# A change to a kernel

A Trainium2 kernel in Tile for eight cores. Each change is traced through the code before it is run; then its result is given, and at the end why.

## The inputs

From the reference program:

~~~python
kernel_name = 'mk_conv_seq_d2_conv_nchw64_1021e3'
~~~

The reference program's inputs, by name, type and shape, before any split over the cores:

~~~text
x: bfloat16 [16, 64, 64, 64]
L0_conv_conv_w1: bfloat16 [64, 64, 3, 3]
L0_conv_conv_b1: bfloat16 [64]
L0_conv_conv_w2: bfloat16 [64, 64, 3, 3]
L0_conv_conv_b2: bfloat16 [64]
L0_conv_in_proj_w: bfloat16 [64, 256]
L0_conv_conv1d_w: bfloat16 [128, 1, 4]
L0_conv_conv1d_b: bfloat16 [128]
L0_conv_x_proj_w: bfloat16 [128, 36]
L0_conv_dt_proj_w: bfloat16 [4, 128]
L0_conv_dt_proj_b: bfloat16 [128]
L0_conv_A_log: bfloat16 [128, 16]
L0_conv_D: bfloat16 [128]
L0_conv_out_proj_w: bfloat16 [128, 64]
L1_conv_w_cam: bfloat16 [64, 64]
L1_conv_w_q: bfloat16 [32, 64]
L1_conv_w_k: bfloat16 [32, 64]
L1_conv_w_v: bfloat16 [64, 64]
L1_conv_w_bn: bfloat16 [64, 128]
~~~

## The kernel

This version passes the check below.

~~~python
import concourse.bass as bass
import concourse.tile as tile
from concourse import mybir
from concourse.masks import make_identity
F32 = mybir.dt.float32
I32 = mybir.dt.int32
BF = mybir.dt.bfloat16
AF = mybir.ActivationFunctionType
ALU = mybir.AluOpType
AX = mybir.AxisListType
T = 1024
CHUNKS = (((0, 1024), (1024, 1024), (2048, 1024), (3072, 1024)),
          ((0, 1024), (1024, 1024), (2048, 1024), (3072, 512), (3584, 512)))
NS = 16
PIECES = (((0, 8),), ((0, 4), (4, 7), (7, 8)))
def input_shard_spec():
    return {"x": (("core_a", "core_b", "hbm"), None, None, None)}
def kernel(tc, ins, outs):
    nc = tc.nc
    out = outs[0]
    with tc.sbuf_pool(name="sb", bufs=1) as sb, tc.psum_pool(name="ps", bufs=1) as ps:
        K(tc, nc, ins, out, sb, ps).run()
class Im:
    pass
class InOrder:
    def __init__(self, tc, eng):
        self.tc, self.eng = tc, eng
    def __getattr__(self, name):
        f = getattr(self.eng, name)
        def g(*a, **k):
            return self.tc.keep_in_program_order(f(*a, **k))
        return g
class Engines:
    def __init__(self, tc, nc):
        self.dram_tensor = nc.dram_tensor
        for e in ("tensor", "vector", "scalar", "gpsimd", "sync"):
            setattr(self, e, InOrder(tc, getattr(nc, e)))
class K:
    def __init__(self, tc, nc, ins, out, sb, ps):
        self.tc, self.nc, self.ins, self.out, self.sb, self.ps = tc, Engines(tc, nc), ins, out, sb, ps
        self.raw = nc
        self.pw = {k[8:]: v for k, v in ins.items() if k.startswith("L0_conv_")}
        self.aw = {k[8:]: v for k, v in ins.items() if k.startswith("L1_conv_")}
        self.n = 0
    def t(self, shape, dt, tag, bufs=1):
        self.n += 1
        return self.sb.tile(shape, dt, name=f"{tag}_{self.n}", tag=tag, bufs=bufs)
    def big(self):
        self.n += 1
        return self.ps.tile([128, 1024], F32, name=f"big_{self.n}", tag="big", bufs=2)
    def yb(self):
        self.n += 1
        return self.ps.tile([128, 1024], F32, name=f"y_{self.n}", tag="y", bufs=1)
    def mm(self, shape=(128, 512), dt=F32):
        self.n += 1
        return self.ps.tile(list(shape), dt, name=f"m_{self.n}", tag="m", bufs=1)
    def av(self):
        self.n += 1
        return self.ps.tile([128, 512], F32, name=f"av_{self.n}", tag="av", bufs=1)
    def job(self, pe, evac, eng="v", first=True):
        self.mq[0 if first else 1].append((pe, evac, eng))
    def job_evac(self, eng="va"):
        if self.mp is not None and self.mp[2] in eng:
            ev, x, _ = self.mp
            self.mp = None
            ev(x)
            return True
        return False
    def job_start(self):
        if self.mp is None:
            for q in self.mq:
                if q:
                    pe, ev, e = q.pop(0)
                    self.mp = (ev, pe(), e)
                    return
    def later(self, d, f):
        assert d > 0
        self.misc.setdefault(self.hs + d, []).append(f)
    def run_misc(self):
        for f in self.misc.pop(self.hs, []):
            f()
        self.job_evac()
    def run(self):
        self.misc, self.hs = {}, 0
        self.hold, self.inflight = False, 0
        self.tail, self.sends, self.copies = False, [], []
        self.mq, self.mp = ([], []), None
        self.groups, self.units, self.cur_av, self.acc_ev = [], [], None, None
        self.t_dve = self.t_act = 0.0
        self.weights()
        self.conv_alloc()
        self.conv_weights(1)
        self.conv1(0, 16, True)
        self.conv1(16, 17, True)
        self.conv_weights(2)
        self.scan_weights()
        self.conv2(0, 16, True)
        im = [self.setup_image(0), self.setup_image(1)]
        self.pre([(im[0], 0)], [])
        steps = [(i, c, k) for i in range(2) for c in range(len(CHUNKS[i])) for k in range(NS // 2)]
        N = len(steps)
        def at(st, f):
            self.misc.setdefault(2 * st, []).append(f)
        at(-3, lambda: self.conv1(17, 33))
        at(-2, self.attn_weights)
        at(-1, lambda: self.conv2(16, 32))
        at(1, lambda: self.conv1(33, 49))
        at(3, lambda: self.pre([(im[0], 1)], [(im[0], 0), (im[0], 1)]))
        at(4, lambda: self.conv2(32, 48))
        at(5, lambda: self.conv1(49, 64))
        at(6, lambda: self.conv2(48, 64))
        at(8, lambda: self.pre([(im[0], 2), (im[1], 2)], [(im[0], 2), (im[1], 2)]))
        at(15, lambda: self.pre([(im[0], 3), (im[1], 3)], [(im[0], 3), (im[1], 3)]))
        at(19, lambda: self.pre([(im[1], 0), (im[1], 1)], [(im[1], 0), (im[1], 1)]))
        self.S = {}
        for s in range(-3, N + 2):
            if s + 3 < N:
                i, c, k = steps[s + 3]
                self.loads(s + 3, im[i], c, k)
            if 0 <= s + 2 < N:
                self.da(s + 2)
            for d in (1, 2):
                if 0 <= s + d < N and (s + d) % 4 == 3 == 2 * d - 1 or 0 <= s + d < N and d == 1 and (s + d) % 4 != 3:
                    self.dbu(s + d)
            for m in range(2):
                self.hs = 2 * s + m
                if 0 <= s < N:
                    self.scan1(s, m)
                self.run_misc()
                if 0 <= s < N:
                    f = self.S[s].n / T
                    self.fill((3.0 if s < 46 else 3.8) * f, 1.04 * f)
                self.job_start()
                while self.sends:
                    self.sends.pop(0)()
            if 0 <= s < N:
                self.hc(s)
            if 2 <= s <= N + 1:
                self.sums(s - 2)
                i, c, k = steps[s - 2]
                if k == NS // 2 - 1:
                    self.later(2, lambda i=i, c=c: self.post(im[i], c))
        for f in self.copies:
            f()
        self.tail = True
        while self.misc or self.work() or self.mp or any(self.mq):
            self.hs += 1
            self.run_misc()
            if self.work():
                self.unit()
            self.job_start()
            while self.sends:
                self.sends.pop(0)()
    def fill(self, dve, act):
        self.t_dve += dve
        self.t_act += act
        while self.work() and self.t_act + 0.9 <= self.t_dve:
            self.unit()
            self.t_act += 0.9
            if not self.job_evac("a"):
                self.job_start()
        if not self.work():
            self.t_act = max(self.t_act, self.t_dve)
    def weights(self):
        nc, t, pw, aw = self.nc, self.t, self.pw, self.aw
        self.xin = t([128, 64, 64], BF, "vT", 2)
        xf = self.ins["x"].rearrange("b c h w -> (b c) h w")
        self.wb, self.cw, self.cb, self.cbs = [], [], [], []
        for k in (1, 2):
            wb = t([128, 128, 9], BF, "h", 4)
            nc.vector.memset(wb[0:64, 64:128, :], 0.0)
            nc.vector.memset(wb[64:128, 0:64, :], 0.0)
            b0 = t([128, 1], BF, f"cb{k}b")
            self.wb.append((wb, b0))
        def conv_dma(k):
            wb, b0 = self.wb[k - 1]
            for im in range(2):
                (nc.scalar, nc.sync)[im].dma_start(
                    out=wb[64 * im:64 * im + 64, 64 * im:64 * im + 64, :].rearrange("p a b -> p (a b)"),
                    in_=pw[f"conv_w{k}"].rearrange("o i a b -> o (i a b)"))
            for im in range(2):
                nc.scalar.dma_start(out=b0[64 * im:64 * im + 64, :], in_=pw[f"conv_b{k}"][:].unsqueeze(1))
        conv_dma(1)
        nc.sync.dma_start(out=self.xin[:, 0:18, :], in_=xf[:, 0:18, :])
        conv_dma(2)
        D = self.D = {}
        def load(name, shape):
            if name not in D:
                D[name] = t(shape, BF, *{"c1": ("fw", 2), "wj": ("res", 2)}.get(name, (name,)))
            return nc.sync.dma_start
        for im in range(2):
            load("win", [128, 256])(out=D["win"][64 * im:64 * im + 64, :], in_=pw["in_proj_w"][:, :])
        load("xp", [128, 36])(out=D["xp"][:], in_=pw["x_proj_w"][:, :])
        load("dtw", [4, 128])(out=D["dtw"][:], in_=pw["dt_proj_w"][:, :])
        load("c1", [128, 128, 4])(out=D["c1"][:].rearrange("p d j -> p (d j)"),
             in_=pw["conv1d_w"].rearrange("d a j -> (d a j)").unsqueeze(0).broadcast_to([128, 512]))
        for name in ("conv1d_b", "dt_proj_b", "D"):
            load(name, [128, 1])(out=D[name][:], in_=pw[name][:].unsqueeze(1))
        alv = pw["A_log"].rearrange("(g d) n -> n d g", d=8)
        for n in range(NS):
            load("al", [128, NS])(out=D["al"][8 * n:8 * n + 8, :], in_=alv[n])
        for r0, r1 in ((18, 34), (34, 64)):
            nc.sync.dma_start(out=self.xin[:, r0:r1, :], in_=xf[:, r0:r1, :])
        load("wq", [32, 64])(out=D["wq"][:], in_=aw["w_q"][:, :])
        load("wk", [32, 64])(out=D["wk"][:], in_=aw["w_k"][:, :])
        load("wcam", [64, 64])(out=D["wcam"][:], in_=aw["w_cam"][:, :])
        load("wbn", [64, 128])(out=D["wbn"][:], in_=aw["w_bn"][:, :])
        load("wv", [128, 64])(out=D["wv"][64:128, :], in_=aw["w_v"][:, :])
        for im in range(2):
            load("wo", [128, 2, 64])(out=D["wo"][:, im, :], in_=pw["out_proj_w"][:, :])
        self.wo = D["wo"]
        idf = t([128, 128], F32, "idf")
        make_identity(self.raw, idf[:])
        idb = t([128, 128], BF, "idb")
        nc.vector.tensor_copy(idb[:], idf[:])
        self.idf, self.idb = idf, idb
    def conv_weights(self, k):
        nc, t = self.nc, self.t
        wb, b0 = self.wb[k - 1]
        wt = t([128, 9, 128], BF, f"cwt{k}")
        for n0, n1, tag in ((0, 5, "m"), (5, 9, "av")):
            p = self.ps.tile([128, 5, 128], BF, name=f"cwp{k}{n0}", tag=tag, bufs=1)
            for j in range(n0, n1):
                self.nc.tensor.transpose(p[:, j - n0, :], wb[:, :, j], self.idb[:])
            nc.vector.tensor_copy(wt[:, n0:n1, :], p[:, 0:n1 - n0, :])
        self.cw.append(wt)
        b1 = t([128, 1], F32, f"cb{k}f")
        nc.vector.tensor_copy(b1[:], b0[:])
        b2 = t([128, 1], F32, f"cb{k}s")
        nc.vector.tensor_scalar(b2[:], b1[:], 0.01, None, ALU.mult)
        self.cbs.append(b2)
        self.cb.append(b1)
    def scan_weights(self):
        nc, t, D = self.nc, self.t, self.D
        idf, idb = self.idf, self.idb
        self.win, self.xp = D["win"], D["xp"]
        p = self.mm((4, 128), BF)
        nc.tensor.transpose(p[:], self.xp[:, 0:4], idb[:])
        xpT = t([4, 128], BF, "xpT")
        nc.vector.tensor_copy(xpT[:], p[:])
        p = self.mm((128, 128))
        nc.tensor.matmul(p[:], xpT[:], D["dtw"][:], start=True, stop=True)
        self.wdt = t([128, 128], BF, "wdt")
        nc.vector.tensor_copy(self.wdt[:], p[:])
        wj = t([128, 4, 128], BF, "res", 2)
        for j in range(4):
            nc.vector.tensor_tensor(wj[:, j, :], self.win[:, 0:128], D["c1"][:, :, j], ALU.mult)
        self.wj = wj
        def vec(key):
            b1 = t([128, 1], F32, key + "f")
            nc.vector.tensor_copy(b1[:], D[key][:])
            return b1
        self.c1b = vec("conv1d_b")
        self.dtb = vec("dt_proj_b")
        Dv = vec("D")
        self.diagD = t([128, 128], BF, "diagD")
        nc.vector.tensor_scalar(self.diagD[:], idf[:], Dv[:], None, ALU.mult)
        i8 = t([128, 8], F32, "i8")
        nc.vector.tensor_reduce(i8[:], idf[:].rearrange("p (n d) -> p d n", d=8), axis=AX.X, op=ALU.add)
        self.sel = t([128, 4, 32], BF, "sel")
        nc.vector.memset(self.sel[:], 0.0)
        for r in range(4):
            nc.vector.tensor_copy(self.sel[:, r, 8 * r:8 * r + 8], i8[:])
        alf = t([128, NS], F32, "alf")
        nc.vector.tensor_scalar(alf[:], D["al"][:], 85.0, None, ALU.min)
        ae = t([128, NS], F32, "ae")
        nc.scalar.activation(ae[:], alf[:], AF.Exp)
        self.A = t([128, NS], F32, "A")
        nc.vector.tensor_scalar(self.A[:], ae[:], -1.0, None, ALU.mult)
    def attn_weights(self):
        nc, t, D = self.nc, self.t, self.D
        idf, idb = self.idf, self.idb
        p = self.mm((64, 64))
        nc.tensor.matmul(p[:], D["wq"][:], D["wk"][:], start=True, stop=True)
        self.gT = t([64, 2, 64], BF, "gT")
        nc.vector.tensor_copy(self.gT[:, 0, :], p[:])
        nc.vector.tensor_copy(self.gT[:, 1, :], p[:])
        ga = t([64, 64], F32, "gabs")
        g1 = t([64, 1], F32, "g1")
        nc.scalar.activation(ga[:], p[:], AF.Abs, accum_out=g1[:])
        p = self.mm((64, 64))
        nc.tensor.transpose(p[:], ga[:], idf[0:64, 0:64])
        g2 = t([64, 1], F32, "g2")
        nc.vector.tensor_reduce(g2[:], p[:], axis=AX.X, op=ALU.add)
        g3 = t([64, 1], F32, "g3")
        nc.vector.tensor_scalar(g3[:], g1[:], g2[:], 0.5, ALU.add, ALU.mult)
        self.gb = t([64, 128], F32, "gb")
        nc.vector.tensor_copy(self.gb[:], g3[:].to_broadcast([64, 128]))
        self.wvc = t([64, 128], BF, "wvc")
        p = self.mm((64, 64), BF)
        nc.tensor.transpose(p[:], D["wcam"][:], idb[0:64, 0:64])
        nc.vector.tensor_copy(self.wvc[:, 64:128], p[:])
        p = self.mm((128, 64), BF)
        nc.tensor.transpose(p[:], D["wbn"][:], idb[0:64, 0:64])
        self.wbnT = t([128, 64], BF, "wbnT")
        nc.vector.tensor_copy(self.wbnT[:], p[:])
        p = self.mm((64, 64))
        nc.tensor.matmul(p[:], D["wv"][64:128, :], self.wbnT[64:128, :], start=True, stop=True)
        nc.vector.tensor_copy(self.wvc[:, 0:64], p[:])
    def conv_alloc(self):
        self.y1 = self.t([128, 64, 64], BF, "vT", 2)
        self.y2 = self.t([128, 64, 64], BF, "xk", 2)
    def conv1(self, r0, r1, first=False):
        self.conv(self.xin, self.y1, 0, r0, r1, first)
    def conv2(self, r0, r1, first=False):
        self.conv(self.y1, self.y2, 1, r0, r1, first)
    def conv(self, src, dst, k, row0, row1, first):
        nc, t = self.nc, self.t
        taps = [(1, 1)] + [(a, b) for a in range(3) for b in range(3) if (a, b) != (1, 1)]
        p = self.big()
        for r0 in range(row0, row1, 8):
            r1 = min(r0 + 8, row1)
            off = 64 * (r0 - row0)
            po = p[:, off:off + 64 * (r1 - r0)].rearrange("p (r w) -> p r w", w=64)
            for q, (dy, dx) in enumerate(taps):
                lo = max(r0, 1 - dy)
                hi = min(r1, 65 - dy)
                wl, wh = max(0, 1 - dx), min(64, 65 - dx)
                self.nc.tensor.matmul(
                    po[:, lo - r0:hi - r0, wl:wh], self.cw[k][:, dy * 3 + dx, :],
                    src[:, lo + dy - 1:hi + dy - 1, wl + dx - 1:wh + dx - 1],
                    start=(q == 0), stop=(q == 8))
        if first:
            self.conv_evac(dst, k, row0, row1, p, first)
        else:
            self.later(1, lambda: self.conv_evac(dst, k, row0, row1, p, first))
    def conv_evac(self, dst, k, row0, row1, p, first):
        nc = self.nc
        x = p[:, 0:64 * (row1 - row0)]
        y = dst[:, row0:row1, :].rearrange("p r w -> p (r w)")
        if first:
            lo = self.t([128, T], F32, "qp", 2)
            nc.scalar.activation(lo[:, 0:64 * (row1 - row0)], x, AF.Identity, bias=self.cbs[k][:], scale=0.01)
            nc.vector.scalar_tensor_tensor(y, x, self.cb[k][:], lo[:, 0:64 * (row1 - row0)], ALU.add, ALU.max)
        else:
            nc.scalar.activation(y, x, AF.Identity, bias=self.cb[k][:])
            z = self.t([128, T], BF, "x1", 1)[:, 0:64 * (row1 - row0)]
            nc.vector.tensor_scalar(z, y, 0.01, None, ALU.mult)
            nc.vector.tensor_tensor(y, y, z, ALU.max)
            self.t_act += 1.0
    def setup_image(self, i):
        t = self.t
        im = Im()
        im.i = i
        im.u, im.zs, im.dr, im.acc = {}, {}, {}, {}
        im.xk = None
        im.carry = t([128, NS], BF, "carry", 2)
        im.xm = im.res = im.mc = None
        im.done, im.stored, im.mine = [], [], {}
        return im
    def pre(self, us_of, zs_of):
        nc, t = self.nc, self.t
        H = (slice(0, 512), slice(512, 1024))
        us = {}
        self.flush()
        def store(im, name, c, src, rows, eng=nc.scalar):
            d = nc.dram_tensor(f"{name}_{im.i}_{c}", [rows, T], BF)
            eng.dma_start(out=d[:, :], in_=src[:])
            im.dr.setdefault(c, {})[name] = d
        def project(group, w, taps):
            ps = [self.big() for _ in group]
            for q in range(2):
                for n, j in enumerate(taps):
                    for (im, c), p in zip(group, ps):
                        pt = slice(64 * im.i, 64 * im.i + 64)
                        y = self.y2[pt].rearrange("p r w -> p (r w)")
                        s0 = c * T + 512 * q
                        sh = 3 - j
                        lo = max(s0, sh)
                        nc.tensor.matmul(p[:, 512 * q + lo - s0:512 * q + 512], w(pt, j), y[:, lo - sh:s0 + 512 - sh],
                                         start=(n == 0), stop=(n == len(taps) - 1))
            return ps
        for g in range(0, len(us_of), 2):
            for (im, c), p in zip(us_of[g:g + 2], project(us_of[g:g + 2], lambda pt, j: self.wj[pt, j, :], (3, 2, 1, 0))):
                us[im.i, c] = t([128, T], BF, "u", 2)
                nc.scalar.activation(us[im.i, c][:], p[:], AF.Silu, bias=self.c1b[:])
        for g in range(0, len(zs_of), 2):
            for (im, c), p in zip(zs_of[g:g + 2], project(zs_of[g:g + 2], lambda pt, j: self.win[pt, 128:256], (3,))):
                z = t([128, T], BF, "zs", 2)
                nc.scalar.activation(z[:], p[:], AF.Silu)
                store(im, "zs", c, z, 128)
        for im, c in us_of:
            u = us[im.i, c]
            de = t([128, T], BF, "de", 2)
            p = self.big()
            for q in range(2):
                nc.tensor.matmul(p[:, H[q]], self.wdt[:], u[:, H[q]], start=True, stop=True)
            nc.scalar.activation(de[:], p[:], AF.Softplus, bias=self.dtb[:])
            store(im, "de", c, de, 128)
            bcs = t([32, T], BF, "bcs", 2)
            p = self.big()
            for q in range(2):
                nc.tensor.matmul(p[0:32, H[q]], self.xp[:, 4:36], u[:, H[q]], start=True, stop=True)
            nc.scalar.activation(bcs[:], p[0:32, :], AF.Copy)
            store(im, "bc", c, bcs, 32)
            du = t([128, T], BF, "du", 2)
            first = c == 0 and im.i == 0
            eng = nc.vector if first else nc.gpsimd
            eng.tensor_tensor(du[:], de[:], u[:], ALU.mult)
            store(im, "du", c, du, 128, nc.sync if first else nc.gpsimd)
            store(im, "u", c, u, 128)
        self.t_act += 2.9 * len(us_of) + len(zs_of) + 3.9
    def loads(self, s, im, c, k):
        nc, t = self.nc, self.t
        o = Im()
        self.S[s] = o
        t0, n = CHUNKS[im.i][c]
        o.im, o.c, o.k, o.n = im, c, k, n
        dr = im.dr[t0 // T]
        ts = slice(t0 % T, t0 % T + n)
        de, du, bc = dr["de"], dr["du"], dr["bc"]
        if k == 0:
            im.br = t([128, T], BF, "br", 2)
            im.cr = t([128, T], BF, "cr", 2)
            nc.sync.dma_start(out=im.br[:, 0:n], in_=bc[0:16, ts].unsqueeze(1).broadcast_to([16, 8, n]))
            nc.sync.dma_start(out=im.cr[:, 0:n], in_=bc[16:32, ts].unsqueeze(1).broadcast_to([16, 8, n]))
        if k == 2:
            im.u[c] = t([128, T], BF, "ul", 2)
            nc.sync.dma_start(out=im.u[c][:, 0:n], in_=dr["u"][:, ts])
        if k == 7:
            im.zs[c] = t([128, T], BF, "zl", 2)
            nc.sync.dma_start(out=im.zs[c][:, 0:n], in_=dr["zs"][:, ts])
        o.br, o.cr = im.br, im.cr
        dev = de[:, ts].rearrange("(j r d) t -> r d j t", r=4, d=8)
        duv = du[:, ts].rearrange("(j r d) t -> r d j t", r=4, d=8)
        r, jj = k // 2, k % 2
        o.dl = t([128, 2, T], BF, "dl", 3)
        o.db = t([128, 2, T], BF, "db", 4)
        for tile_, view in ((o.dl, dev), (o.db, duv)):
            for m in range(2):
                nc.sync.dma_start(out=tile_[:, m, 0:n],
                                  in_=view[r][:, 2 * jj + m, :].unsqueeze(0).broadcast_to([16, 8, n]))
    def dbu(self, s):
        o = self.S[s]
        n = o.n
        eng = self.nc.gpsimd if s % 4 == 3 else self.nc.vector
        eng.tensor_tensor(o.db[:, :, 0:n], o.db[:, :, 0:n], o.br[:, 0:n].unsqueeze(1).to_broadcast([128, 2, n]),
                          ALU.mult)
    def da(self, s):
        o = self.S[s]
        o.da = []
        for m in range(2):
            g = 4 * (2 * (o.k % 2) + m) + o.k // 2
            d = self.t([128, T], F32, "da", 6)
            self.nc.scalar.activation(d[:, 0:o.n], o.dl[:, m, 0:o.n], AF.Exp, scale=self.A[:, g:g + 1])
            o.da.append(d)
    def scan1(self, s, m):
        nc = self.nc
        o = self.S[s]
        if m == 0:
            o.h = self.t([128, 2, T], BF, "h", 4)
        g = 2 * o.k + m
        init = 0.0 if o.c == 0 else o.im.carry[:, g:g + 1]
        nc.vector.tensor_tensor_scan(o.h[:, m, 0:o.n], o.da[m][:, 0:o.n], o.db[:, m, 0:o.n], init, ALU.mult, ALU.add)
    def hc(self, s):
        nc = self.nc
        o = self.S[s]
        n = o.n
        if o.c < len(CHUNKS[o.im.i]) - 1:
            nc.gpsimd.tensor_copy(o.im.carry[:, 2 * o.k:2 * o.k + 2].unsqueeze(2), o.h[:, :, n - 1:n])
        nc.gpsimd.tensor_tensor(o.h[:, :, 0:n], o.h[:, :, 0:n], o.cr[:, 0:n].unsqueeze(1).to_broadcast([128, 2, n]),
                                ALU.mult)
    def sums(self, s):
        nc = self.nc
        o = self.S.pop(s)
        im, c = o.im, o.c
        r, jj = o.k // 2, o.k % 2
        if o.k == 0:
            im.py = self.yb()
            for q in range(o.n // 512):
                nc.tensor.matmul(im.py[:, 512 * q:512 * q + 512], self.diagD[:], im.u[c][:, 512 * q:512 * q + 512],
                                 start=True, stop=False)
        for q in range(o.n // 512):
            for m in range(2):
                j = 2 * jj + m
                nc.tensor.matmul(im.py[32 * j:32 * j + 32, 512 * q:512 * q + 512], self.sel[:, r, :],
                                 o.h[:, m, 512 * q:512 * q + 512], start=False, stop=(r == 3),
                                 tile_position=(0, 32 * j))
    def post(self, im, c):
        nc, t = self.nc, self.t
        t0, n = CHUNKS[im.i][c]
        nq = n // 512
        sl = slice(t0, t0 + n)
        H = (slice(0, 512), slice(512, 1024))
        eng = "a" if im.i == 0 else "v"
        yg = t([128, T], BF, "yg", 1)
        nc.vector.tensor_tensor(yg[:, 0:n], im.py[:, 0:n], im.zs[c][:, 0:n], ALU.mult)
        x1 = t([128, T], BF, "x1", 1)
        if im.xk is None:
            im.xk = t([128, 4096], BF, "xk", 2)
            im.qp = t([128, 4096], BF, "qp", 2)
            im.vT = t([128, 32, 192], BF, "vT", 2)
            nc.gpsimd.memset(im.vT[:, :, 64:128], 1.0)
        def out_proj(q):
            def pe():
                p = self.mm()
                self.nc.tensor.matmul(p[:], self.wo[:].rearrange("p a b -> p (a b)"), yg[:, H[q]], start=True, stop=True)
                return p
            def evac(p):
                self.evac(im, x1[:, H[q]], p[:])
                if q == nq - 1:
                    self.later(2 if im.i == 0 else 1, bound)
            self.job(pe, evac, eng)
        def bound():
            xm = t([64, 1], F32, "xm", 4)
            nc.vector.tensor_reduce(xm[:], x1[0:64, 0:n], axis=AX.X, op=ALU.max, apply_absolute_value=True)
            if im.xm is not None:
                xn = t([64, 1], F32, "xm", 4)
                nc.vector.tensor_tensor(xn[:], xm[:], im.xm[:], ALU.max)
                xm = xn
            im.xm = xm
            if c == 0:
                im.x1d = nc.dram_tensor(f"x1_{im.i}", [64, 4096], BF)
            nc.sync.dma_start(out=im.x1d[:, sl], in_=x1[0:64, 0:n])
            x2 = t([64, 1], F32, "x2", 2)
            nc.vector.tensor_tensor(x2[:], xm[:], xm[:], ALU.mult)
            def pe():
                p = self.mm((128, 1))
                self.nc.tensor.matmul(p[:], self.gb[:], x2[:], start=True, stop=True)
                return p
            def evac(p):
                s = t([128, 1], F32, "s", 2)
                nc.vector.tensor_scalar(s[:], p[:], 30.0, None, ALU.is_le)
                im.s = s
                nc.vector.tensor_scalar(im.xk[:, sl], x1[:, 0:n], s[:], None, ALU.mult)
                for q in range(nq):
                    qproj(q)
                for h in range(nq):
                    values(h)
                if t0 + n == 4096:
                    self.fallback(im)
            self.later(1, lambda: self.job(pe, evac))
        def qproj(q):
            def pe():
                p = self.mm()
                self.nc.tensor.matmul(p[:], self.gT[:].rearrange("p a b -> p (a b)"), x1[0:64, H[q]], start=True, stop=True)
                return p
            def evac(p):
                dst = im.qp[:, t0 + 512 * q:t0 + 512 * q + 512]
                if im.i == 0:
                    self.nc.scalar.activation(dst, p[:], AF.Copy, scale=im.s[:])
                    self.t_act += 0.5
                else:
                    nc.vector.tensor_scalar(dst, p[:], im.s[:], None, ALU.mult)
            self.job(pe, evac, eng)
        def values(h):
            m0 = t0 // 128 + 4 * h
            def pe():
                p = self.mm()
                for q in range(4):
                    m = m0 + q
                    self.nc.tensor.matmul(p[:, 128 * q:128 * q + 128], im.xk[0:64, 128 * m:128 * m + 128], self.wvc[:],
                             start=True, stop=True)
                return p
            def evac(p):
                dst = im.vT[:, m0:m0 + 4, :].rearrange("p a (b e) -> p a b e", b=3)[:, :, 0:3:2, :]
                self.evac(im, dst, p[:].rearrange("p (a b e) -> p a b e", a=4, b=2))
                if h == nq - 1:
                    self.extend(im, c)
            self.job(pe, evac, eng)
        for q in range(nq):
            out_proj(q)
    def evac(self, im, dst, src):
        if im.i == 0:
            self.nc.scalar.activation(dst, src, AF.Copy)
            self.t_act += 0.5
        else:
            self.nc.vector.tensor_copy(dst, src)
    def extend(self, im, c):
        t0, n = CHUNKS[im.i][c]
        k1 = (t0 + n) // 128
        pending = {g[1]: g for g in self.groups if g[0] is im}
        for qb in range(k1 // 4):
            if qb in pending:
                pending[qb][3] = k1
            else:
                self.groups.append([im, qb, 0 if qb >= t0 // 512 else t0 // 128, k1])
        if k1 == 32:
            self.groups.sort(key=lambda g: (g[0].i, g[1]) if g[0] is im else (g[0].i, 0))
    def work(self):
        return self.units or self.groups
    def peek(self, j):
        while len(self.units) <= j and self.groups:
            im, qb, m0, m1 = self.groups.pop(0)
            self.units += [[im, qb, m, m == m0, m == m1 - 2, None] for m in range(m0, m1, 2)]
        return self.units[j] if j < len(self.units) else None
    def energy(self, u):
        if u is None or u[5] is not None:
            return
        im, qb, m = u[0:3]
        u[5] = p = self.big()
        self.inflight += 1
        for g in range(2):
            self.nc.tensor.matmul(p[:, 512 * g:512 * g + 512],
                                  im.xk[64 * g:64 * g + 64, 128 * (m + g):128 * (m + g) + 128],
                                  im.qp[64 * g:64 * g + 64, 512 * qb:512 * qb + 512], start=True, stop=True)
    def unit(self):
        nc, t = self.nc, self.t
        u = self.peek(0)
        im, qb, m, first, end, _ = u
        self.energy(u)
        if not self.hold:
            self.energy(self.peek(1))
        pt = t([128, 1024], BF, "P", 3)
        nc.scalar.activation(pt[:], u[5][:], AF.Exp)
        self.inflight -= 1
        if not self.hold:
            self.energy(self.peek(2))
        if self.acc_ev is not None:
            self.acc_ev()
            self.acc_ev = None
        if first:
            self.cur_av = self.av()
        po = self.cur_av
        for g in range(2):
            nc.tensor.matmul(po[:], im.vT[:, m + g, 0:128], pt[:, 512 * g:512 * g + 512],
                             start=(first and g == 0), stop=(end and g == 1))
        self.units.pop(0)
        if end:
            def ev():
                a = t([128, 512], F32, "acc", 9)
                nc.scalar.activation(a[:], po[:], AF.Copy)
                self.t_act += 0.48
                def add():
                    if qb in im.acc:
                        (nc.vector if self.tail else nc.gpsimd).tensor_tensor(a[:], a[:], im.acc[qb][:], ALU.add)
                    im.acc[qb] = a
                    if m == 30:
                        im.done.append(qb)
                        if im.mc is not None:
                            self.finals(im)
                self.later(1, add)
            if not self.work():
                ev()
            else:
                self.acc_ev = ev
    def channel(self, im):
        nc, t = self.nc, self.t
        e0 = t([64, 64], F32, "ce0", 2)
        e = t([64, 64], F32, "ce", 2)
        sm = t([64, 1], F32, "csm", 2)
        nm = t([64, 1], F32, "cnm", 2)
        def energy():
            p = self.mm((64, 64))
            for m in range(32):
                self.nc.tensor.matmul(p[:], im.vT[:, m, 128:192], im.vT[:, m, 128:192], start=(m == 0), stop=(m == 31))
            return p
        def rowmax(p):
            mx = t([64, 1], F32, "cmx", 2)
            nc.vector.tensor_copy(e0[:], p[:])
            nc.vector.tensor_reduce(mx[:], e0[:], axis=AX.X, op=ALU.max)
            nc.vector.tensor_scalar(nm[:], mx[:], -1.0, None, ALU.mult)
            self.later(2, lambda: self.nc.scalar.activation(e[:], e0[:], AF.Exp, bias=nm[:], accum_out=sm[:]))
            self.later(3, normalise)
        def normalise():
            r = t([64, 1], F32, "crc", 2)
            nc.vector.reciprocal(r[:], sm[:])
            at = t([64, 64], BF, "cat", 2)
            nc.vector.tensor_scalar(at[:], e[:], r[:], None, ALU.mult)
            def pe():
                p = self.mm((64, 64))
                self.nc.tensor.matmul(p[:], at[:], self.wbnT[0:64, :], start=True, stop=True)
                return p
            def evac(p):
                im.mc = t([64, 64], BF, "mc", 2)
                nc.vector.tensor_copy(im.mc[:], p[:])
                self.finals(im)
            self.later(1, lambda: self.job(pe, evac))
        self.job(energy, rowmax)
    def finals(self, im):
        done, im.done = im.done, []
        for n, qb in enumerate(done):
            self.later(n + 1, lambda qb=qb: self.final(im, qb))
    def final(self, im, qb):
        nc, t = self.nc, self.t
        a = im.acc[qb]
        r = t([64, 512], F32, "fr", 1)
        nc.vector.reciprocal(r[:], a[64:128, :])
        w = t([64, 512], BF, "fw", 2)
        (nc.vector if self.tail else nc.gpsimd).tensor_tensor(w[:], a[0:64, :], r[:], ALU.mult)
        def pe1():
            pf = self.mm((64, 512))
            qs = slice(512 * qb, 512 * qb + 512)
            nc.tensor.matmul(pf[:], im.mc[:], im.xk[0:64, qs], start=True, stop=False)
            nc.tensor.matmul(pf[:], self.idb[0:64, 0:64], im.xk[0:64, qs], start=False, stop=False)
            nc.tensor.matmul(pf[:], self.idb[0:64, 0:64], w[:], start=False, stop=True)
            return pf
        def evac1(pf):
            im.res = t([64, 512], BF, "res", 2)
            r0, c0 = 64 * (qb // 2 % 2), 512 * (qb % 2)
            nc.vector.scalar_tensor_tensor(im.res[:], pf[:], im.s[0:64, :], im.slow[qb // 4][r0:r0 + 64, c0:c0 + 512],
                                           ALU.mult, ALU.add)
            for b0, b1 in PIECES[im.i]:
                if b0 <= qb < b1:
                    if (b0, b1) not in im.mine:
                        im.mine[b0, b1] = nc.dram_tensor(f"mine_{im.i}_{b0}", [64, 512 * (b1 - b0)], BF)
                    nc.sync.dma_start(out=im.mine[b0, b1][:, 512 * (qb - b0):512 * (qb - b0) + 512], in_=im.res[:])
                    im.stored.append(qb)
                    if all(q in im.stored for q in range(b0, b1)):
                        self.sends.append(lambda: self.send(im, b0, b1))
                    break
        self.later(1, lambda: self.job(pe1, evac1, first=False))
    def send(self, im, b0, b1):
        nc = self.raw
        from concourse.kernels.custom_comms.mesh import tile_mesh_allgather_device
        mine = im.mine[b0, b1]
        w = 512 * (b1 - b0)
        ev = nc.dram_tensor(f"every_{im.i}_{b0}", [8, 64, w], BF)
        tile_mesh_allgather_device(self.tc, ev[:, :, :], mine[:, :], replica_groups=[list(range(8))])
        o = self.out.rearrange("(r i) c h w -> r i c (h w)", i=2)[:, im.i, :, 512 * b0:512 * b1]
        if self.tail:
            nc.gpsimd.dma_start(out=o, in_=ev[:, :, :])
        else:
            self.copies.append(lambda: self.nc.gpsimd.dma_start(out=o, in_=ev[:, :, :]))
    def flush(self):
        self.hold = True
        while self.inflight:
            self.unit()
            self.t_act += 0.9
        self.hold = False
    def fallback(self, im):
        tc, nc, t = self.tc, self.raw, self.t
        im.slow = [t([128, 1024], BF, "du", 2) for _ in range(2)]
        for x in im.slow:
            self.nc.gpsimd.memset(x[:], 0.0)
        si = t([1, 1], I32, "si", 2)
        self.nc.vector.tensor_copy(si[:], im.s[0:1, :])
        def load():
            im.safe = nc.values_load(si[:], min_val=0, max_val=1)
        def branch():
            self.flush()
            if self.mp is not None:
                self.job_evac()
            with tc.If(im.safe < 1):
                self.true_max(im)
            self.later(1, lambda: self.channel(im))
        self.later(2, load)
        self.later(4, branch)
    def true_max(self, im):
        tc, nc, t = self.tc, self.raw, self.t
        X = [t([64, 1024], BF, ("u", "zs")[b // 2], 2) for b in range(4)]
        for b in range(4):
            nc.sync.dma_start(out=X[b][:], in_=im.x1d[:, 1024 * b:1024 * b + 1024])
        vS = [t([128, 16, 64], BF, "de", 2) for _ in range(2)]
        cS = [t([128, 16, 64], BF, "bcs", 2) for _ in range(2)]
        for m in range(32):
            if m % 4 == 0:
                p = self.mm()
            nc.tensor.matmul(p[:, 128 * (m % 4):128 * (m % 4) + 128], X[m // 8][:, 128 * (m % 8):128 * (m % 8) + 128],
                             self.wvc[:], start=True, stop=True)
            if m % 4 == 3:
                pv = p[:].rearrange("p (a e) -> p a e", a=4)
                ms = slice(m % 16 - 3, m % 16 + 1)
                nc.vector.tensor_copy(vS[m // 16][:, ms, :], pv[:, :, 0:64])
                nc.vector.tensor_copy(cS[m // 16][:, ms, :], pv[:, :, 64:128])
        p = self.mm((64, 64))
        for m in range(32):
            nc.tensor.matmul(p[:], cS[m // 16][:, m % 16, :], cS[m // 16][:, m % 16, :], start=(m == 0), stop=(m == 31))
        mx = t([64, 1], F32, "cmx", 2)
        nc.vector.tensor_reduce(mx[:], p[:], axis=AX.X, op=ALU.max)
        nm = t([64, 1], F32, "cnm", 2)
        nc.vector.tensor_scalar(nm[:], mx[:], -1.0, None, ALU.mult)
        e = t([64, 64], F32, "ce", 2)
        sm = t([64, 1], F32, "csm", 2)
        nc.scalar.activation(e[:], p[:], AF.Exp, bias=nm[:], accum_out=sm[:])
        r = t([64, 1], F32, "crc", 2)
        nc.vector.reciprocal(r[:], sm[:])
        at = t([64, 64], BF, "cat", 2)
        nc.vector.tensor_scalar(at[:], e[:], r[:], None, ALU.mult)
        p = self.mm((64, 64))
        nc.tensor.matmul(p[:], at[:], self.wbnT[0:64, :], start=True, stop=True)
        mc = t([64, 64], BF, "smc")
        nc.vector.tensor_copy(mc[:], p[:])
        qs = t([64, 128], BF, "sq")
        mx4 = t([128, 4], F32, "smx")
        nmx = t([128, 1], F32, "snm")
        sums = t([128, 4], F32, "ssum")
        rs = t([128, 1], F32, "srs")
        acc = t([128, 64], F32, "sacc")
        w = t([128, 64], BF, "sw")
        P = t([128, 1024], BF, "P", 3)
        PT = t([128, 8, 128], BF, "P", 3)
        for b in range(4):
            with tc.For_i(0, 1024, 128) as i:
                xq = X[b][:, bass.ds(i, 128)]
                p = self.mm((64, 128))
                nc.tensor.matmul(p[:], self.gT[:, 0, :], xq, start=True, stop=True)
                nc.vector.tensor_copy(qs[:], p[:])
                def energy(mb):
                    p = self.big()
                    for h in range(2):
                        nc.tensor.matmul(p[:, 512 * h:512 * h + 512], qs[:], X[mb][:, 512 * h:512 * h + 512],
                                         start=True, stop=True)
                    return p
                for mb in range(4):
                    p = energy(mb)
                    nc.vector.tensor_reduce(mx4[:, mb:mb + 1], p[:], axis=AX.X, op=ALU.max)
                nc.vector.tensor_reduce(nmx[:], mx4[:], axis=AX.X, op=ALU.max)
                nc.vector.tensor_scalar(nmx[:], nmx[:], -1.0, None, ALU.mult)
                for mb in range(4):
                    p = energy(mb)
                    nc.scalar.activation(P[:], p[:], AF.Exp, bias=nmx[:], accum_out=sums[:, mb:mb + 1])
                    p = self.mm((128, 8, 128), BF)
                    for j in range(8):
                        nc.tensor.transpose(p[:, j, :], P[:, 128 * j:128 * j + 128], self.idb[:])
                    nc.vector.tensor_copy(PT[:], p[:])
                    p = self.mm((128, 64))
                    for j in range(8):
                        nc.tensor.matmul(p[:], PT[:, j, :], vS[mb // 2][:, 8 * (mb % 2) + j, :], start=(j == 0),
                                         stop=(j == 7))
                    if mb == 0:
                        nc.vector.tensor_copy(acc[:], p[:])
                    else:
                        nc.vector.tensor_tensor(acc[:], p[:], acc[:], ALU.add)
                nc.vector.tensor_reduce(rs[:], sums[:], axis=AX.X, op=ALU.add)
                nc.vector.reciprocal(rs[:], rs[:])
                nc.vector.tensor_scalar(w[:], acc[:], rs[:], None, ALU.mult)
                p = self.mm((64, 128))
                nc.tensor.matmul(p[:], w[:], self.idb[:], start=True, stop=False)
                nc.tensor.matmul(p[:], mc[:], xq, start=False, stop=False)
                nc.tensor.matmul(p[:], self.idb[0:64, 0:64], xq, start=False, stop=True)
                r0 = 64 * (b % 2)
                nc.vector.tensor_copy(im.slow[b // 2][r0:r0 + 64, bass.ds(i, 128)], p[:])
~~~

## The check

Each version is built for the chip and then run in the instruction-level simulator with its race detector on. The run must end, and the outputs must be finite and agree with the reference within bounds. A version can fail by a data race, a semaphore race, a deadlock, NaN or inf, wrong values, a read of memory that it has not written, or a refusal by the build. The simulator fills memory that was never written with NaN and refuses most reads of bytes that still belong to an earlier tile. Tile gives a tile its slot at its first write; tiles of one tag take their slots in the order in which the code first writes them, while other ready work may be reordered; a deadlock over slots is found when the kernel is built.

## Change 1, to the kernel above

~~~diff
--- before.py
+++ after.py
@@ -82,7 +82,7 @@
         self.job_evac()
     def run(self):
         self.misc, self.hs = {}, 0
-        self.hold, self.inflight = False, 0
+        self.hold, self.inflight, self.block = False, 0, False
         self.tail, self.sends, self.copies = False, [], []
         self.mq, self.mp = ([], []), None
         self.groups, self.units, self.cur_av, self.acc_ev = [], [], None, None
@@ -96,22 +96,22 @@
         self.scan_weights()
         self.conv2(0, 16, True)
         im = [self.setup_image(0), self.setup_image(1)]
-        self.pre([(im[0], 0)], [])
+        self.pre([(im[0], 0)], [], True)
         steps = [(i, c, k) for i in range(2) for c in range(len(CHUNKS[i])) for k in range(NS // 2)]
         N = len(steps)
         def at(st, f):
             self.misc.setdefault(2 * st, []).append(f)
         at(-3, lambda: self.conv1(17, 33))
-        at(-2, self.attn_weights)
-        at(-1, lambda: self.conv2(16, 32))
+        at(0, lambda: self.conv2(16, 32))
         at(1, lambda: self.conv1(33, 49))
-        at(3, lambda: self.pre([(im[0], 1)], [(im[0], 0), (im[0], 1)]))
+        at(3, self.attn_weights)
+        at(2, lambda: self.pre([(im[0], 1)], [(im[0], 0), (im[0], 1)]))
         at(4, lambda: self.conv2(32, 48))
         at(5, lambda: self.conv1(49, 64))
-        at(6, lambda: self.conv2(48, 64))
-        at(8, lambda: self.pre([(im[0], 2), (im[1], 2)], [(im[0], 2), (im[1], 2)]))
+        at(7, lambda: self.pre([(im[0], 2), (im[1], 2)], [(im[0], 2), (im[1], 2)]))
+        at(9, lambda: self.conv2(48, 64))
         at(15, lambda: self.pre([(im[0], 3), (im[1], 3)], [(im[0], 3), (im[1], 3)]))
-        at(19, lambda: self.pre([(im[1], 0), (im[1], 1)], [(im[1], 0), (im[1], 1)]))
+        at(23, lambda: self.pre([(im[1], 0), (im[1], 1)], [(im[1], 0), (im[1], 1)]))
         self.S = {}
         for s in range(-3, N + 2):
             if s + 3 < N:
@@ -154,7 +154,7 @@
     def fill(self, dve, act):
         self.t_dve += dve
         self.t_act += act
-        while self.work() and self.t_act + 0.9 <= self.t_dve:
+        while self.work() and not self.block and self.t_act + 0.9 <= self.t_dve:
             self.unit()
             self.t_act += 0.9
             if not self.job_evac("a"):
@@ -334,9 +334,11 @@
             nc.vector.scalar_tensor_tensor(y, x, self.cb[k][:], lo[:, 0:64 * (row1 - row0)], ALU.add, ALU.max)
         else:
             nc.scalar.activation(y, x, AF.Identity, bias=self.cb[k][:])
-            z = self.t([128, T], BF, "x1", 1)[:, 0:64 * (row1 - row0)]
-            nc.vector.tensor_scalar(z, y, 0.01, None, ALU.mult)
-            nc.vector.tensor_tensor(y, y, z, ALU.max)
+            def leak():
+                z = self.t([128, T], BF, "x1", 1)[:, 0:64 * (row1 - row0)]
+                nc.vector.tensor_scalar(z, y, 0.01, None, ALU.mult)
+                nc.vector.tensor_tensor(y, y, z, ALU.max)
+            self.later(2, leak)
             self.t_act += 1.0
     def setup_image(self, i):
         t = self.t
@@ -348,15 +350,18 @@
         im.xm = im.res = im.mc = None
         im.done, im.stored, im.mine = [], [], {}
         return im
-    def pre(self, us_of, zs_of):
+    def pre(self, us_of, zs_of, first=False):
         nc, t = self.nc, self.t
         H = (slice(0, 512), slice(512, 1024))
         us = {}
         self.flush()
         def store(im, name, c, src, rows, eng=nc.scalar):
             d = nc.dram_tensor(f"{name}_{im.i}_{c}", [rows, T], BF)
-            eng.dma_start(out=d[:, :], in_=src[:])
             im.dr.setdefault(c, {})[name] = d
+            if first:
+                eng.dma_start(out=d[:, :], in_=src)
+            else:
+                self.later(2, lambda: nc.sync.dma_start(out=d[:, :], in_=src))
         def project(group, w, taps):
             ps = [self.big() for _ in group]
             for q in range(2):
@@ -370,36 +375,45 @@
                         nc.tensor.matmul(p[:, 512 * q + lo - s0:512 * q + 512], w(pt, j), y[:, lo - sh:s0 + 512 - sh],
                                          start=(n == 0), stop=(n == len(taps) - 1))
             return ps
-        for g in range(0, len(us_of), 2):
-            for (im, c), p in zip(us_of[g:g + 2], project(us_of[g:g + 2], lambda pt, j: self.wj[pt, j, :], (3, 2, 1, 0))):
+        pu = project(us_of, lambda pt, j: self.wj[pt, j, :], (3, 2, 1, 0))
+        def rest():
+            for (im, c), p in zip(us_of, pu):
                 us[im.i, c] = t([128, T], BF, "u", 2)
                 nc.scalar.activation(us[im.i, c][:], p[:], AF.Silu, bias=self.c1b[:])
-        for g in range(0, len(zs_of), 2):
-            for (im, c), p in zip(zs_of[g:g + 2], project(zs_of[g:g + 2], lambda pt, j: self.win[pt, 128:256], (3,))):
+            for (im, c), p in zip(zs_of, project(zs_of, lambda pt, j: self.win[pt, 128:256], (3,))):
                 z = t([128, T], BF, "zs", 2)
                 nc.scalar.activation(z[:], p[:], AF.Silu)
-                store(im, "zs", c, z, 128)
-        for im, c in us_of:
-            u = us[im.i, c]
-            de = t([128, T], BF, "de", 2)
+                store(im, "zs", c, z[:], 128)
+            for im, c in us_of:
+                u = us[im.i, c]
+                de = t([128, T], BF, "de", 2)
+                p = self.big()
+                for q in range(2):
+                    nc.tensor.matmul(p[:, H[q]], self.wdt[:], u[:, H[q]], start=True, stop=True)
+                nc.scalar.activation(de[:], p[:], AF.Softplus, bias=self.dtb[:])
+                store(im, "de", c, de[:], 128)
+                du = t([128, T], BF, "du", 2)
+                eng = nc.vector if first else nc.gpsimd
+                eng.tensor_tensor(du[:], de[:], u[:], ALU.mult)
+                store(im, "du", c, du[:], 128, nc.sync)
+            bcs = t([64, T], BF, "bcs", 2)
             p = self.big()
             for q in range(2):
-                nc.tensor.matmul(p[:, H[q]], self.wdt[:], u[:, H[q]], start=True, stop=True)
-            nc.scalar.activation(de[:], p[:], AF.Softplus, bias=self.dtb[:])
-            store(im, "de", c, de, 128)
-            bcs = t([32, T], BF, "bcs", 2)
-            p = self.big()
-            for q in range(2):
-                nc.tensor.matmul(p[0:32, H[q]], self.xp[:, 4:36], u[:, H[q]], start=True, stop=True)
-            nc.scalar.activation(bcs[:], p[0:32, :], AF.Copy)
-            store(im, "bc", c, bcs, 32)
-            du = t([128, T], BF, "du", 2)
-            first = c == 0 and im.i == 0
-            eng = nc.vector if first else nc.gpsimd
-            eng.tensor_tensor(du[:], de[:], u[:], ALU.mult)
-            store(im, "du", c, du, 128, nc.sync if first else nc.gpsimd)
-            store(im, "u", c, u, 128)
-        self.t_act += 2.9 * len(us_of) + len(zs_of) + 3.9
+                for n, (im, c) in enumerate(us_of):
+                    nc.tensor.matmul(p[32 * n:32 * n + 32, H[q]], self.xp[:, 4:36], us[im.i, c][:, H[q]], start=True,
+                                     stop=True, tile_position=(0, 32 * n))
+            m = 32 * len(us_of)
+            nc.scalar.activation(bcs[0:m, :], p[0:m, :], AF.Copy)
+            for n, (im, c) in enumerate(us_of):
+                store(im, "bc", c, bcs[32 * n:32 * n + 32, :], 32)
+                store(im, "u", c, us[im.i, c][:], 128)
+            self.t_act += 2 * len(us_of) + len(zs_of) + 0.9 + 3.9
+            self.block = False
+        if first:
+            rest()
+        else:
+            self.block = True
+            self.later(1, rest)
     def loads(self, s, im, c, k):
         nc, t = self.nc, self.t
         o = Im()
@@ -409,18 +423,12 @@
         dr = im.dr[t0 // T]
         ts = slice(t0 % T, t0 % T + n)
         de, du, bc = dr["de"], dr["du"], dr["bc"]
-        if k == 0:
-            im.br = t([128, T], BF, "br", 2)
-            im.cr = t([128, T], BF, "cr", 2)
-            nc.sync.dma_start(out=im.br[:, 0:n], in_=bc[0:16, ts].unsqueeze(1).broadcast_to([16, 8, n]))
-            nc.sync.dma_start(out=im.cr[:, 0:n], in_=bc[16:32, ts].unsqueeze(1).broadcast_to([16, 8, n]))
         if k == 2:
             im.u[c] = t([128, T], BF, "ul", 2)
             nc.sync.dma_start(out=im.u[c][:, 0:n], in_=dr["u"][:, ts])
         if k == 7:
             im.zs[c] = t([128, T], BF, "zl", 2)
             nc.sync.dma_start(out=im.zs[c][:, 0:n], in_=dr["zs"][:, ts])
-        o.br, o.cr = im.br, im.cr
         dev = de[:, ts].rearrange("(j r d) t -> r d j t", r=4, d=8)
         duv = du[:, ts].rearrange("(j r d) t -> r d j t", r=4, d=8)
         r, jj = k // 2, k % 2
@@ -430,6 +438,13 @@
             for m in range(2):
                 nc.sync.dma_start(out=tile_[:, m, 0:n],
                                   in_=view[r][:, 2 * jj + m, :].unsqueeze(0).broadcast_to([16, 8, n]))
+            if k == 0 and tile_ is o.dl:
+                im.br = t([128, T], BF, "br", 2)
+                nc.sync.dma_start(out=im.br[:, 0:n], in_=bc[0:16, ts].unsqueeze(1).broadcast_to([16, 8, n]))
+        if k == 0:
+            im.cr = t([128, T], BF, "cr", 2)
+            nc.sync.dma_start(out=im.cr[:, 0:n], in_=bc[16:32, ts].unsqueeze(1).broadcast_to([16, 8, n]))
+        o.br, o.cr = im.br, im.cr
     def dbu(self, s):
         o = self.S[s]
         n = o.n
@@ -619,11 +634,13 @@
         if end:
             def ev():
                 a = t([128, 512], F32, "acc", 9)
-                nc.scalar.activation(a[:], po[:], AF.Copy)
+                old = im.acc.get(qb)
+                r = a[:].bitcast(BF)[:, 0:512] if m == 30 else a[:]
+                nc.scalar.activation(r if old is None else a[:], po[:], AF.Copy)
                 self.t_act += 0.48
                 def add():
-                    if qb in im.acc:
-                        (nc.vector if self.tail else nc.gpsimd).tensor_tensor(a[:], a[:], im.acc[qb][:], ALU.add)
+                    if old is not None:
+                        (nc.vector if self.tail else nc.gpsimd).tensor_tensor(r, a[:], old[:], ALU.add)
                     im.acc[qb] = a
                     if m == 30:
                         im.done.append(qb)
@@ -673,17 +690,26 @@
             self.later(n + 1, lambda qb=qb: self.final(im, qb))
     def final(self, im, qb):
         nc, t = self.nc, self.t
-        a = im.acc[qb]
-        r = t([64, 512], F32, "fr", 1)
-        nc.vector.reciprocal(r[:], a[64:128, :])
-        w = t([64, 512], BF, "fw", 2)
-        (nc.vector if self.tail else nc.gpsimd).tensor_tensor(w[:], a[0:64, :], r[:], ALU.mult)
+        a = im.acc[qb][:].bitcast(BF)
+        w = [None]
+        def pe0():
+            p = self.mm((128, 4, 128), BF)
+            for j in range(4):
+                nc.tensor.transpose(p[:, j, :], a[:, 128 * j:128 * j + 128], self.idb[:])
+            return p
+        def evac0(p):
+            r = t([128, 4], F32, "fr", 2)
+            nc.vector.reciprocal(r[:], p[:, :, 64])
+            w[0] = t([128, 4, 64], BF, "fw", 2)
+            nc.vector.tensor_tensor(w[0][:], p[:, :, 0:64], r[:].unsqueeze(2).to_broadcast([128, 4, 64]), ALU.mult)
+            self.later(1, lambda: self.job(pe1, evac1))
         def pe1():
             pf = self.mm((64, 512))
             qs = slice(512 * qb, 512 * qb + 512)
             nc.tensor.matmul(pf[:], im.mc[:], im.xk[0:64, qs], start=True, stop=False)
             nc.tensor.matmul(pf[:], self.idb[0:64, 0:64], im.xk[0:64, qs], start=False, stop=False)
-            nc.tensor.matmul(pf[:], self.idb[0:64, 0:64], w[:], start=False, stop=True)
+            for j in range(4):
+                nc.tensor.matmul(pf[:, 128 * j:128 * j + 128], w[0][:, j, :], self.idb[:], start=False, stop=(j == 3))
             return pf
         def evac1(pf):
             im.res = t([64, 512], BF, "res", 2)
@@ -699,7 +725,7 @@
                     if all(q in im.stored for q in range(b0, b1)):
                         self.sends.append(lambda: self.send(im, b0, b1))
                     break
-        self.later(1, lambda: self.job(pe1, evac1, first=False))
+        self.job(pe0, evac0, first=False)
     def send(self, im, b0, b1):
         nc = self.raw
         from concourse.kernels.custom_comms.mesh import tile_mesh_allgather_device
~~~

### Trace

1. The hunks in order.
   - `self.block` is added.
   - `at()` slots move: conv2 to 0, 4 and 9; `attn_weights` to 3; `pre` to 2, 7, 15 and 23.
   - `fill` checks `block`.
   - The conv leak goes to `later(2)` (tag `x1`, one slot).
   - `pre` is split into the u projection and `rest` one half-step later. Stores move to sync at `later(2)`, and `bcs` becomes `[64, T]` with two column tiles.
   - `br` and `cr` loads move within `loads`.
   - `acc` of a finished block is written as bf16 in the first half of its own bytes.
   - `final` gains a PE transpose (tag `m`), `fr` `[128,4]` x2, `fw` `[128,4,64]`, and four small matmuls.

2. Does each conv read finished rows? In half-steps, conv1(17,33) runs at -6, its evac at -5 and its leak at -3. conv2(16,32) runs at 0 and needs y1 rows 15 to 32, all written. conv1(33,49) at 2 leaks at 5, and conv2(32,48) is at 8. conv1(49,64) at 10 leaks at 13, and conv2(48,64) is at 18 with its leak at 21. Every reader follows its leak.

3. Does `pre` read finished y2? Chunk 1 at half-step 4 needs rows 15 to 31. conv2(16,32) evacuates at 1 and leaks at 3, so it does. Chunk 2 at 14 follows the leak at 11. Chunk 3 at 30 follows 21. Image 1 chunks 0 and 1 at 46 are late but need only old rows.

4. Are the DRAM tensors written before their loads? The tightest is zs of chunk 0: `pre` at 4, `rest` at 5, store at 7. The load with `k == 7` belongs to step 7 and is issued at the top of s=4, after half-step 7. Chunk 1's de is loaded at s=5. Chunk 2 stores at 17 and loads at s=13 (half-step 26). Image 1 chunk 0 stores at 49 and loads at s=29. The dictionary entry `im.dr...[name] = d` is set before either path. The margin of one half-step is enough.

5. Can the held `pu` tiles deadlock `big` (two slots)? `pre` flushes first, so `inflight` is 0. With two images `pu` fills both slots from 14 to 15. No conv starts there (10 and 18 are the neighbours), and `not self.block` stops `fill` from calling `unit`. In `rest` the Silu reads of `pu` precede the z projection's writes. At 46 and 47 likewise only job tiles of tag `m` can be made; image 0's `branch` is past 64. Conv2 at 18 is also before any attention unit, since step 7's `post` is at 21. No cycle forms.

6. Tag `x1`: at 21 both the last leak and `post` use it. The leak was registered during 19's misc, `post` after it at the end of s=9, so the list is leak then post. The leak's tile is finished in text before `x1` is first written. Source slots `u`, `zs`, `de`, `du` (two each) take at most two tiles per `rest`, and the next `pre` comes after the stores. `vT`: xin's last read at 10 precedes the memset at 21. `res` holds `wj` until 46; results come well after.

7. Is the `bcs` matmul legal? Stationary is `[128,32]`, output partitions 32n to 32n+32, `tile_position=(0, 32 * n)`. The Trainium skill's PSUM page says the zero region is bank by written quadrant, so the two `start=True` writes do not clear each other. The activation reads `p[0:m]`, with m 32 or 64, all written.

8. `loads`: `im.br` and `im.cr` are set before `o.br, o.cr = im.br, im.cr`, on k == 0 and kept afterwards. `dbu` and `hc` run later in text. This closes at once.

9. `acc`: `r` covers bytes 0 to 1023, the input `a` bytes 0 to 2047. Does the overlapping add corrupt its input? Element i is written at 2i and read at 4i, so writes trail reads in an ascending pass. The VectorE page gives `tensor_tensor` no 2-port mode, so no half-way port runs ahead. On GpSimd the two reads also go forward. With `old is None` the activation writes bf16 directly and the unwritten half is never read.

10. `old` is now taken in `ev`, earlier than in `add`. Could a second group of one qb finish before the first `add`? Pending groups of a qb are merged by `pending[qb][3] = k1`, so two groups follow each other only if one was already popped into `units`. A group has at least two units, and `ev` normally waits for the next unit, so, `flush` apart, three units must fall in one half-step with the same qb adjacent. After a sort the front is the lowest qb, so this needs qb 0 to be in progress at that moment. `fill` grants about (3.0-1.04)/0.9, near two units, and the tail does one unit per half-step with `run_misc` first. The coincidence is narrow but not excluded by the text.

11. `final`: four bf16 transposes of `[128,128]` into a `[128,4,128]` bf16 tile, 1024 bytes, one bank. Row = query, columns 0 to 63 values, 64 the denominator, because `vT[:, :, 64:128]` is 1. `reciprocal` reads `[128,4]`; the multiply has one PSUM input. `w[0][:, j, :]` as stationary with `idb` gives `w^T`, 64 by 128, into its own columns, accumulating on the two earlier full-width matmuls. The stop mark lies on the last columns only; conv's last tap likewise does not cover its whole output, and `last_mm` has no effect on the bits. The rounding of sums to bf16 costs some 0.4 %, beside a result already bf16.

12. Slots of `fw` (two) and `acc` (nine): pe1 is queued in `mq[0]`, ahead of any pe0 in `mq[1]`, so at most two `fw` tiles are open. `acc` is released only when pe0's transposes run. Image 0 holds up to eight and image 1's first fits the ninth. Its second needs one early final; those run during image 0's later blocks, each several units long, while competing first-class jobs number about seven per chunk. The release comes in time by this estimate.

13. Weighing: no certain fault appears. The riskiest new access is the narrowing in-place add of step 9, closed by forward order and the lack of a 2-port mode. Lesser doubts are the `old` capture and the later `acc` release. The forecast is a pass.

Verdict before the run: it passes the check (chance of passing: 76 in 100).

### Result

The version passed the check.

## Why change 1 passed

A near version produced NaN or inf:

~~~text
concourse.bass_interp.WorkerFailure: Worker process crashed during simulation: 1 (exit code 1), 2 (exit code 1), 3 (exit code 1), 4 (exit code 1), 5 (exit code 1), 6 (exit code 1), 7 (exit code 1), 8 (exit code 1)
Worker 1 raised bass_rust.NonfiniteError: zs_0_0 has 131072 nan elements, 100%
(The other workers' errors are in this exception's `raised`, and on stderr.)
~~~

From that version to this one:

~~~diff
--- before.py
+++ after.py
@@ -105,6 +105,6 @@
         at(0, lambda: self.conv2(16, 32))
         at(1, lambda: self.conv1(33, 49))
-        at(2, self.attn_weights)
-        at(3, lambda: self.pre([(im[0], 1)], [(im[0], 0), (im[0], 1)]))
+        at(3, self.attn_weights)
+        at(2, lambda: self.pre([(im[0], 1)], [(im[0], 0), (im[0], 1)]))
         at(4, lambda: self.conv2(32, 48))
         at(5, lambda: self.conv1(49, 64))
@@ -362,5 +362,5 @@
                 eng.dma_start(out=d[:, :], in_=src)
             else:
-                self.later(3, lambda: nc.sync.dma_start(out=d[:, :], in_=src))
+                self.later(2, lambda: nc.sync.dma_start(out=d[:, :], in_=src))
         def project(group, w, taps):
             ps = [self.big() for _ in group]
~~~

Chunk 0's `zs` was the narrow place. Its load is issued by `loads` under `if k == 7`, for step 7, at the top of s=4, before half-step 8. In the passing version `pre` runs at half-step 4 (`at(2, ...)`), `rest` at 5 by `self.later(1, rest)`, and the store at 7 by `self.later(2, ...)`. That is the last half-step before the load, so there is no spare one.

In the near version `pre` was at 6, `rest` at 7 and the store at 10. `im.dr.setdefault(c, {})[name] = d` was already filled at 7, so the load found the tensor by name and read it before the code wrote it. The message names it: `zs_0_0 has 131072 nan elements, 100%`, that is 128 x 1024, the whole tensor.

Either edit alone would give a store at 8 or 9, still after the load (not run). In the near version chunk 1's `de` load at the top of s=5, before half-step 10, would also have preceded its store.

The rule comes from the code, with the check's own statement on memory: a load written before the store depends on nothing, and the simulator fills unwritten memory with NaN.

On a chip. No chip run of this version is shown, and a pass in the simulator leaves that open.

The trace in hindsight. Step 4 decided it: it named chunk 0's `zs` as tightest and counted 4, 5, 7 against the load at the top of s=4. One step is false. Step 10 says `fill` "grants about (3.0-1.04)/0.9, near two units"; the code has `3.0 if s < 46 else 3.8`, so from s=46 a full chunk gives (3.8-1.04)/0.9, about 3.07. That larger grant does not reach the case it feared, though: a second group of only two units comes from image 1's 512-column chunks, extended from s=69 on at the earliest, where `f` is 0.5 and the grant is about (1.9-0.52)/0.9, or 1.5 units. The same step's "the tail does one unit per half-step" is false as well: `branch` calls `flush` inside `run_misc`, which can run two units in flight before the tail's own `self.unit()`, so three can fall in that half-step. The pass settles that doubt about `old` for these inputs, and the forward in-place add of step 9 in the simulator. Step 12's `acc` release was an estimate; the successful build settles it.

To carry over. When producers of a DRAM scratch tensor are deferred by a schedule of half-steps, count the store's half-step against the half-step in which the first load is written, for each tensor; registering the tensor early only hides a late store.
